# A change to a kernel

A Trainium2 kernel in raw Bass. Each change is traced through the code before it is run; then its result is given, and at the end why.

## The inputs

From the reference program:

~~~python
kernel_name = 'mk_flamingo_gated_d1_seqx_r8_d8fb70'
~~~

The reference program's inputs, by name, type and shape:

~~~text
x: float32 [8, 256, 128]
ctx_1024: float32 [8, 1601, 128]
g_xattn: float32 [1]
g_ffn: float32 [1]
L0_xattn_Wq: float32 [128, 128]
L0_xattn_Wkv: float32 [16, 128]
L0_xattn_Wc: float32 [128, 128]
L0_ffn_router_w: float32 [32, 128]
L0_ffn_router_bias: float32 [32]
L0_ffn_gate_w: float32 [32, 128, 128]
L0_ffn_up_w: float32 [32, 128, 128]
L0_ffn_down_w: float32 [32, 128, 128]
L0_ffn_sgate_w: float32 [512, 128]
L0_ffn_sup_w: float32 [512, 128]
L0_ffn_sdown_w: float32 [128, 512]
~~~

## The kernel

This version passes the check below. Parts that the changes do not touch are left out, as marked.

~~~python
import concourse.bass as bass
from concourse import mybir
from contextlib import ExitStack
F32, BF16, F16, U32 = mybir.dt.float32, mybir.dt.bfloat16, mybir.dt.float16, mybir.dt.uint32
ALU, ACT, AX = mybir.AluOpType, mybir.ActivationFunctionType, mybir.AxisListType
B, L, D, M = 8, 256, 128, 1601
H, DH = 16, 8
LT = L // 128
CHUNK = [401, 400, 400, 400]
CSTART = [0, 401, 801, 1201]
NSTACK = 48
EPS = 1e-5
NT = B * L // 128
E, K, HID = 32, 4, 128
SHC = 4
NDENSE = NT * K
ITEMS = NDENSE + E
PAIRS = ITEMS // 2
TABLE = E + NT + NT + 1 + NDENSE + 128 + 128
STAGES = 5
class Count:
    def __init__(self, per, const):
        self.per, self.const = per, const
    def __mul__(self, k):
        return Count(self.per * k, self.const * k)
    def __add__(self, k):
        return Count(self.per, self.const + k)
    def __sub__(self, k):
        return self + -k
class Step:
    def __init__(self, it, c):
        self.it, self.c = it, c
    def on(self, stage):
        return 0 <= self.c - stage < B if self.it is None else True
    def b(self, stage):
        return Count(2, self.c - stage)
    def half(self, stage):
        return Count(1, (self.c - stage) // 2)
    def par(self, stage):
        return (self.c - stage) % 2
    def value(self, count):
        if self.it is None:
            return count.const
        return self.it * count.per + count.const
    def wait(self, eng, sem, count):
        if self.it is None and count.const <= 0:
            return
        assert count.const > 0, (sem, count.const)
        eng.wait_ge(sem, self.value(count))
def build(nc, x, ctx_rows, ctx_t, wq_t, wk_rep, wv_t, wc_t, kmask, g_xattn, g_ffn, table, router_t, router_bias,
          gate_up_t, down_t, sgate_t, sup_t, sdown_t, out):
    ctx = ExitStack()
    with ctx:
        def sb(name, shape, dt=F32):
            return ctx.enter_context(nc.sbuf_tensor(name, shape, dt))
        def ps(name, shape, dt=F32):
            return ctx.enter_context(nc.psum_tensor(name, shape, dt))
        def sem(name):
            return ctx.enter_context(nc.semaphore(name))
        def sem2(name):
            return [sem(name + "0"), sem(name + "1")]
        q_scr = nc.dram_tensor("q_scr", (B, 3, DH, H, L), BF16).ap()
        att_scr = nc.dram_tensor("att_scr", (B, 4, 16, 1024), F32).ap()
        x2_scr = nc.dram_tensor("x2_scr", (B * L, D), F32).ap()
        y_scr = nc.dram_tensor("y_scr", (ITEMS, 128, D), F32).ap()
        ident = sb("ident", [128, 128])
# ... lines 67 to 124 left out
        at = 0
# ... lines 126 to 146 left out
        item_i = sb("item_i", [128, 2], U32)
        item_row = sb("item_row", [1, 2 * 128], U32)
# ... lines 149 to 152 left out
        xs_t = stacks[:, :].bitcast(F32)
        shared = wide[:, 0:2048].rearrange("p (t d) -> p t d", d=D)
        gathered = wide[:, 2048:4096].rearrange("p (b g d) -> p b g d", b=4, g=4)
        back = wide[:, 4096:6144].rearrange("p (b k d) -> p b k d", b=4, k=K)
        sel = back.rearrange("p b k d -> p (b k d)").rearrange("p (t k e) -> p t k e", t=NT, k=K)
        x_item = flat_probs[:, 0:512].rearrange("p (b w n) -> p b w n", b=2, w=2)
# ... lines 159 to 170 left out
        lg = ps("lg", [128, 2, 512])
        pv = ps("pv", [128, 512])
        misc = ps("misc", [128, 512])
# ... lines 174 to 192 left out
        NL, NA, NK_, NS_, NO = 6, 8, 4, 3, 4
        def passed(eng, st):
            if st.it is not None:
                eng.sem_inc(waits_passed, 1)
        class Chain:
            def __init__(self, eng, st, sm, stage, per):
                self.eng, self.st, self.sm, self.base, self.per, self.n = eng, st, sm, st.b(stage) * per, per, 0
            def link(self, ins, wait=True):
                self.n += 1
                ins.then_inc(self.sm, 1)
                if wait:
                    self.wait()
            def wait(self):
                self.st.wait(self.eng, self.sm, self.base + self.n)
                passed(self.eng, self.st)
            def end(self):
                assert self.n == self.per, self.n
        def dram_batch(ap, st, stage):
            return ap[bass.ds(st.value(st.b(stage)), 1)]
        def load_ctx(sp, st, stage):
            p = st.par(stage)
            st.wait(sp, score_done, st.b(stage) * 8 - 8)
            passed(sp, st)
            sp.dma_start(ctx_sb[:, p], dram_batch(ctx_t, st, stage).rearrange("o d m -> (o d) m")).then_inc(ctx_loaded[p], 16)
# ... lines 217 to 265 left out
        def pool_step(pool, st):
# ... lines 267 to 279 left out
            if st.on(1):
                for t in range(LT):
# ... lines 282 to 284 left out
                    nc.gpsimd.indirect_dma_start(
                        out=mem[:, t], out_offset=None, in_=ctx_rows,
                        in_offset=bass.IndirectOffsetOnAxis(ap=row_at[:, t], axis=0)).then_inc(mem_gathered[t], 16)
            if st.on(4):
                st.wait(pool, var2_ready, st.b(4) + 1)
                nc.gpsimd.tensor_tensor(rstd2[:, :], var_eps2[:, :], expo[:, :], ALU.pow).then_inc(rstd2_ready, 1)
            if st.on(0):
                p = st.par(0)
                st.wait(pool, q_ready, st.b(0) + 1)
                if st.it is None:
                    st.wait(pool, q_written[1 - p], Count(0, 48 * ((st.c + 1) // 2)) if p == 1 else Count(0, 48 * (st.c // 2)))
                else:
                    st.wait(pool, q_written[1 - p], (st.half(0) + p) * 48)
# ... lines 298 to 307 left out
        def score_tile(pe, st, t):
            p = st.par(1)
            for c, (at, n) in enumerate(zip(CSTART, CHUNK)):
                if t == 0:
                    st.wait(pe, max_reduced, st.b(3) * 16 + 12 + c + 1) if st.it is not None or st.c >= 3 else None
                    if st.it is None and st.c < 3:
                        st.wait(pe, score_copied, st.b(1) * 8 - 3 + c)
# ... lines 315 to 318 left out
                nc.tensor.matmul(ring[:, c, 0:n], q_t[:, p, 128 * t:128 * t + 128], ctx_sb[:, p, at:at + n],
                                 start=True, stop=True).then_inc(score_done, 1)
        def max_fill(pe, st, n):
            p = st.par(2)
# ... lines 323 to 342 left out
        def exp_fill(pe, st, n):
            p = st.par(3)
            c, j = n // 2, n % 2
            st.wait(pe, exp_done, st.b(3) * 16 + n - 1)
            nc.tensor.matmul(lg[:, n % 2], k_exp[:, p, 128 * j:128 * j + 128], q_exp[:, p, 512 * c:512 * c + 512],
                             start=True, stop=True).then_inc(exp_mm, 1)
        def pv_round(pe, st, r):
            p = st.par(3)
            st.wait(pe, kv_kept, st.b(3) * 2 + 2)
            st.wait(pe, exp_done, st.b(3) * 16 + 8 * r + 8)
            st.wait(pe, pv_copied, st.b(3) * 2 + r)
            for j in range(LT):
                for g in range(4):
                    c = 4 * r + g
                    last = nc.tensor.matmul(pv[32 * g:32 * g + 32], v_aug[:, p, j], probs[:, j, 512 * c:512 * c + 512],
                                            start=(j == 0), stop=(j == LT - 1))
            last.then_inc(pv_done, 1)
        def pe_step(pe, st):
# ... lines 361 to 370 left out
            if st.on(0):
                st.wait(pe, xn_ready, st.b(0) * LT + LT)
                st.wait(pe, shift_ready, st.b(3) * 2 + 2) if st.on(3) else None
                for t in range(LT):
                    last = nc.tensor.transpose(misc[:, 128 * t:128 * t + 128], xn[:, t], ident[:, :])
# ... lines 376 to 384 left out
            if st.on(0):
                st.wait(pe, xn_t_ready, st.b(0) + 1)
                nc.tensor.matmul(misc[:, 0:L], wq_sb[:, :], xn_t[:, :], start=True, stop=True).then_inc(q_done, 1)
            if st.on(3):
                p = st.par(3)
# ... lines 390 to 449 left out
        def copy_scores(act, st, t):
            if t == 0:
                st.wait(act, argmax_read, st.b(1) * LT - 1)
            else:
                st.wait(act, argmax_read, st.b(1) * LT)
            for c, (at, n) in enumerate(zip(CSTART, CHUNK)):
                st.wait(act, score_done, st.b(1) * 8 + 4 * t + c + 1)
                nc.scalar.copy(score_sb[:, t, at:at + n], ring[:, c, 0:n]).then_inc(score_copied, 1)
        def exp_tile(act, st, n):
            c, j = n // 2, n % 2
            st.wait(act, exp_mm, st.b(3) * 16 + n + 1)
            if n % 8 == 0:
                st.wait(act, pv_done, st.b(3) * 2 + n // 8 - 1)
            nc.scalar.activation(probs[:, j, 512 * c:512 * c + 512], lg[:, n % 2], ACT.Exp,
                                 scale=DH ** -0.5).then_inc(exp_done, 1)
        def act_step(act, st):
            if st.on(1):
                copy_scores(act, st, 0)
            if st.on(0):
                st.wait(act, xn_t_done, st.b(0) + 1)
                st.wait(act, q_done, st.b(0))
                nc.scalar.copy(xn_t[:, :], misc[:, 0:L]).then_inc(xn_t_ready, 1)
            if st.on(1):
                copy_scores(act, st, 1)
            if st.on(0):
# ... lines 475 to 477 left out
                st.wait(act, q_split, st.b(0) * 4 - 4)
                nc.scalar.copy(q_t[:, p], misc[:, 0:L]).then_inc(q_ready, 1)
            if st.on(3):
                for n in range(12):
                    exp_tile(act, st, n)
                st.wait(act, pv_done, st.b(3) * 2 + 1)
                st.wait(act, att_written, st.b(3) * 64)
                nc.scalar.copy(att_raw[:, 0], pv[:, :]).then_inc(pv_copied, 1)
            if st.on(4):
                st.wait(act, x2_t_done, st.b(4) + 1)
                nc.scalar.copy(x2_t[:, :], misc[:, 0:L]).then_inc(x2_t_ready, 1)
                nc.scalar.copy(x2_all[:, bass.ds(st.value(st.b(4) * L), L)], misc[:, 0:L]).then_inc(x2_t_ready, 1)
            if st.on(1):
                st.wait(act, mem_t_done, st.b(1) + 1)
                st.wait(act, kv_done, st.b(1))
                nc.scalar.copy(mem_t[:, :], misc[:, 0:L]).then_inc(mem_t_ready, 1)
            if st.on(3):
                for n in range(12, 16):
                    exp_tile(act, st, n)
            if st.on(3):
                st.wait(act, pv_done, st.b(3) * 2 + 2)
                nc.scalar.copy(att_raw[:, 1], pv[:, :]).then_inc(pv_copied, 1)
        def argmax_tile(dve, st, t, ch):
            st.wait(dve, score_copied, st.b(1) * 8 + 4 * t + 4)
            passed(dve, st)
            ch.link(nc.vector.max(top8[:, t], score_sb[:, t]))
            nc.vector.max_index(top_at[:, t], top8[:, t], score_sb[:, t]).then_inc(argmax_read, 1)
            st.wait(dve, argmax_read, st.b(1) * LT + t + 1)
            st.wait(dve, mem_gathered[t], st.b(1) * 16)
            passed(dve, st)
            nc.vector.tensor_tensor(row_at[:, t], top_at[:, t, 0:1], row_base[:, :], ALU.add).then_inc(row_ready, 1)
        def reduce_max(dve, st, n):
            p = st.par(2)
            t, hp = n // 8, n % 8
            st.wait(dve, max_done, st.b(2) * 16 + n + 1)
            nc.vector.tensor_reduce(row_max[:, p, t, 2 * hp:2 * hp + 2], ring[:, n % 4].rearrange("p (w m) -> p w m", w=2),
                                    AX.X, ALU.max).then_inc(max_reduced, 1)
        def dve_step(dve, st):
            if st.on(3):
                p = st.par(3)
                st.wait(dve, max_reduced, st.b(3) * 16 + 16)
                st.wait(dve, shift_t_done, st.b(3))
                nc.vector.tensor_scalar(neg_max[:, :], row_max[:, p], -1.0, None, ALU.mult).then_inc(neg_ready, 1)
            if st.on(0):
                p = st.par(0)
                ch = Chain(dve, st, dve_ln, 0, 2 * LT)
                xb = x_in[:, bass.ds(st.value(st.b(0) * LT), LT)]
                for t in range(LT):
                    ch.link(nc.vector.bn_stats(stats[:, t], xb[:, t]), wait=False)
                ch.wait()
                for t in range(LT):
                    ch.link(nc.vector.bn_aggr(mean_var[:, t], stats[:, t]), wait=False)
                ch.wait()
                ch.end()
                nc.vector.tensor_scalar(var_eps[:, :], mean_var[:, :, 1], EPS, None, ALU.add).then_inc(var_ready, 1)
                st.wait(dve, rstd_ready, st.b(0) + 1)
                st.wait(dve, xn_t_done, st.b(0))
# ... lines 535 to 537 left out
            if st.on(3):
                st.wait(dve, shift_t_done, st.b(3) + 1)
                st.wait(dve, shift_loaded, st.b(3) * 32)
                nc.vector.tensor_copy(shift_hi[:, :], misc[0:H, 0:L]).then_inc(shift_ready, 1)
                st.wait(dve, shift_ready, st.b(3) * 2 + 1)
                nc.vector.tensor_tensor(shift_lo[:, :], misc[0:H, 0:L], shift_hi[:, :], ALU.subtract).then_inc(shift_ready, 1)
            if st.on(1):
                argmax_ch = Chain(dve, st, dve_argmax, 1, LT)
# ... lines 546 to 555 left out
            if st.on(1):
                argmax_tile(dve, st, 1, argmax_ch)
                argmax_ch.end()
                st.wait(dve, row_ready, st.b(1) * LT + LT)
                nc.vector.tensor_scalar(row_base[:, :], row_base[:, :], float(M), None, ALU.add).then_inc(row_base_set, 1)
                st.wait(dve, row_base_set, st.b(1) + 2)
            for n in range(4, 16):
                if st.on(2):
                    reduce_max(dve, st, n)
                if n == 8 and st.on(4):
# ... lines 566 to 573 left out
                    for t in range(LT):
                        ch.link(nc.vector.bn_stats(stats2[:, t], xb[:, t]), wait=False)
                    ch.wait()
                    for t in range(LT):
                        ch.link(nc.vector.bn_aggr(mean_var2[:, t], stats2[:, t]), wait=False)
                    ch.wait()
                    ch.end()
                    nc.vector.tensor_scalar(var_eps2[:, :], mean_var2[:, :, 1], EPS, None, ALU.add).then_inc(var2_ready, 1)
                if n == 11 and st.on(4):
                    st.wait(dve, rstd2_ready, st.b(4) + 1)
# ... lines 584 to 592 left out
            if st.on(1):
# ... lines 594 to 597 left out
                st.wait(dve, kv_kept, st.b(1) * 2 - 2)
                nc.vector.tensor_copy(v_raw[:, p], misc[:, L:L + LT * DH].rearrange("p (j v) -> p j v", v=DH)).then_inc(v_ready, 1)
                ch.link(nc.vector.tensor_copy(k_work[:, 0], keys))
                ch.link(nc.vector.scalar_tensor_tensor(k_rest[:, :], k_work[:, 0], kmask_sb[:, 0:1], keys, ALU.mult, ALU.add))
# ... lines 602 to 604 left out
                nc.vector.scalar_tensor_tensor(k_max[:, p], k_work[:, 1], kmask_sb[:, 1:2], k_rest[:, :],
                                               ALU.mult, ALU.add).then_inc(k_ready, 1)
        def run(nc_engine, eng, step):
            for c in range(STAGES - 1):
                step(eng, Step(None, c))
            with eng.Fori(0, (B - STAGES + 1) // 2) as it:
                for u in range(2):
                    step(eng, Step(it, STAGES - 1 + u))
            for c in range(B, B + STAGES - 1):
                step(eng, Step(None, c))
        routed = sem("routed")
        exp_ready, mask_ready, rank_done, onehots_ready, slot_done = (
            sem("exp_ready"), sem("mask_ready"), sem("rank_done"), sem("onehots_ready"), sem("slot_done"))
        slot_ready, items_ready, items_loaded, pos_ready = sem("slot_ready"), sem("items_ready"), sem("items_loaded"), sem("pos_ready")
        sh_done, sh_silu, sh_hid, sh_out, sh_copied = sem("sh_done"), sem("sh_silu"), sem("sh_hid"), sem("sh_out"), sem("sh_copied")
        rows_gathered = [sem(f"rows_gathered{i}") for i in range(4)]
        xs_done, xs_copied = sem("xs_done"), sem("xs_copied")
        item_x, gu_done, silu_done, hid_ready = sem("item_x"), sem("gu_done"), sem("silu_done"), sem("hid_ready")
        hid_t_done, hid_t_ready, y_done, y_copied = sem("hid_t_done"), sem("hid_t_ready"), sem("y_done"), sem("y_copied")
        y_stored = [sem("y_stored0"), sem("y_stored1")]
        back_gathered = [sem(f"back_gathered{i}") for i in range(4)]
        mixed, result_ready, out_stored = sem("mixed"), sem("result_ready"), [sem(f"out_stored{i}") for i in range(4)]
        pad_zeroed = sem("pad_zeroed")
        token_named, pos_named = sem("token_named"), sem("pos_named")
        def bc(ap, axis, shape):
            return ap.unsqueeze(axis).broadcast_to(shape)
        def softmax_and_top(dve):
            n = [0]
            def step(ins):
                n[0] += 1
                ins.then_inc(routed, 1)
                dve.wait_ge(routed, n[0])
            top1, total, inv, four, inv4 = (small[:, i] for i in range(5))
            ex = onehot.rearrange("p t k e -> p (t k e)")[:, 0:NT * E].rearrange("p (t e) -> p t e", e=E)
            dve.wait_ge(logit_ready, B)
            step(nc.vector.tensor_reduce(top1, logits[:, :], AX.X, ALU.max))
            step(nc.vector.tensor_tensor(logits[:, :], logits[:, :], bc(top1, 2, [128, NT, E]), ALU.subtract))
            dve.wait_ge(exp_ready, 1)
# ... lines 643 to 645 left out
            for t in range(NT):
                ins = nc.vector.max(top_p[:, t], logits[:, t])
            step(ins)
            for t in range(NT):
# ... lines 650 to 671 left out
            def positions(base):
                step(nc.vector.tensor_tensor(ranks[:, :], lg[:, 0].rearrange("p (t e) -> p t e", e=E), bc(base, 1, [128, NT, E]), ALU.add))
                step(nc.vector.tensor_tensor(sel, onehot, bc(ranks[:, :], 2, [128, NT, K, E]), ALU.mult))
                step(nc.vector.tensor_reduce(pos[:, :], sel, AX.X, ALU.add))
# ... lines 676 to 680 left out
            for t in range(NT):
                for k in range(K):
                    nc.vector.tensor_scalar(onehot_g[:, t * K + k], rows_f16[:, 128:128 + NDENSE], pos_g[:, t, k:k + 1],
                                            token_no[:, t:t + 1], ALU.is_equal, ALU.mult)
                    nc.vector.tensor_scalar(onehot_r[:, t * K + k], rows_f16[:, 0:128], pos_r[:, t, k:k + 1],
                                            None, ALU.is_equal).then_inc(onehots_ready, 1)
            ended, no_e, g, at_tile, at_start, off = (item[:, c:c + 1] for c in range(6))
            cmp, hot = counts[:, 8], counts[:, 9]
# ... lines 689 to 699 left out
            step(nc.vector.tensor_copy(item_i[:, 0:1], no_e))
            nc.vector.tensor_copy(item_i[:, 1:2], off).then_inc(items_ready, 1)
            dve.wait_ge(slot_done, 1)
            nc.vector.tensor_copy(slot_token[:, :], misc[:, 0:NDENSE]).then_inc(slot_ready, 1)
            step(nc.vector.tensor_scalar(row_base_e, tile_at, 128.0, None, ALU.mult))
            positions(row_base_e)
# ... lines 706 to 719 left out
        def pe_shared(pe, n):
            for c in range(SHC):
                b = 2 * (c % 2)
                if isinstance(n, int):
                    if 4 * n + c >= 2:
                        pe.wait_ge(sh_hid, 4 * n + c - 1)
                else:
                    pe.wait_ge(sh_hid, n * 4 + (c - 1))
                xs = x2_all[:, bass.ds(n * 512, 512)]
                nc.tensor.matmul(ring[:, b], sgate_sb[:, c], xs, start=True, stop=True)
                nc.tensor.matmul(ring[:, b + 1], sup_sb[:, c], xs, start=True, stop=True).then_inc(sh_done, 1)
            pe.wait_ge(sh_hid, n * 4 + 4)
            if not isinstance(n, int) or n:
                pe.wait_ge(sh_copied, n)
            for t in range(4):
                for c in range(SHC):
                    last = nc.tensor.matmul(pv[:, 128 * t:128 * t + 128], hid_s[:, c, 128 * t:128 * t + 128], sdown_sb[:, c],
                                            start=(c == 0), stop=(c == SHC - 1))
            last.then_inc(sh_out, 1)
        def act_shared(act, n):
            for c in range(SHC):
                act.wait_ge(sh_done, n * 4 + (c + 1))
                if isinstance(n, int):
                    if 4 * n + c >= 2:
                        act.wait_ge(sh_hid, 4 * n + c - 1)
                else:
                    act.wait_ge(sh_hid, n * 4 + (c - 1))
                nc.scalar.activation(silu_s[:, c % 2], ring[:, 2 * (c % 2)], ACT.Silu).then_inc(sh_silu, 1)
            act.wait_ge(sh_out, n + 1)
            nc.scalar.copy(shared.rearrange("p t d -> p (t d)")[:, bass.ds(n * 512, 512)], pv[:, :]).then_inc(sh_copied, 1)
        def dve_shared(dve, n):
            for c in range(SHC):
                dve.wait_ge(sh_silu, n * 4 + (c + 1))
                if (not isinstance(n, int) or n) and c == 0:
                    dve.wait_ge(sh_out, n)
                nc.vector.tensor_tensor(hid_s[:, c], silu_s[:, c % 2], ring[:, 2 * (c % 2) + 1], ALU.mult).then_inc(sh_hid, 1)
        def pe_xs(pe, n, u, first):
            pe.wait_ge(rows_gathered[u], (n - u) * 16 + 64)
            if not first or u >= 2:
                pe.wait_ge(xs_copied, n - 1)
            for g in range(4):
                last = nc.tensor.transpose(lg[:, u % 2, 128 * g:128 * g + 128], gathered[:, u, g], ident[:, :])
            last.then_inc(xs_done, 1)
        def act_xs(act, n, u):
            act.wait_ge(xs_done, n + 1)
            nc.scalar.copy(xs_t[:, bass.ds(n * 512, 512)], lg[:, u % 2]).then_inc(xs_copied, 1)
        def pool_rows(pool, n, u, first):
            if not first:
                pool.wait_ge(xs_done, n - 3)
                pool.sem_inc(waits_passed, 1)
            nc.gpsimd.tensor_copy(token_now[:, u], slot_token[:, bass.ds(n * 4, 4)]).then_inc(token_named, 1)
            pool.wait_ge(token_named, n + 1)
            if not first:
                pool.sem_inc(waits_passed, 1)
            for g in range(4):
                nc.gpsimd.indirect_dma_start(
                    out=gathered[:, u, g], out_offset=None, in_=x2_scr,
                    in_offset=bass.IndirectOffsetOnAxis(ap=token_now[:, u, g:g + 1], axis=0)).then_inc(rows_gathered[u], 16)
        def item_value(eng, q, w, c, top):
            return eng.value_load(item_row[0:1, bass.ds(q * 4 + (2 * w + c), 1)], min_val=0, max_val=top)
        def pe_gate_up(pe, q, b, first):
            pe.wait_ge(item_x, q + 1)
            if not first:
                pe.wait_ge(hid_ready, q - 1)
            for w in range(2):
                e = item_value(pe, q, w, 0, E - 1)
                last = nc.tensor.matmul(ring[:, b, 256 * w:256 * w + 256], x_item[:, b, w], gu_sb[:, bass.ds(e, 1)].rearrange("p o n -> p (o n)"),
                                        start=True, stop=True)
            last.then_inc(gu_done, 1)
        def pe_transpose_hid(pe, q, b, first):
            pe.wait_ge(hid_ready, q + 1)
            if not first:
                pe.wait_ge(hid_t_ready, q - 1)
            for w in range(2):
                last = nc.tensor.transpose(ring[:, 2 + b, 128 * w:128 * w + 128], hid[:, b, w], ident[:, :])
            last.then_inc(hid_t_done, 1)
        def pe_down(pe, q, b, first):
            pe.wait_ge(hid_t_ready, q + 1)
            if not first:
                pe.wait_ge(y_copied, q - 1)
            for w in range(2):
                e = item_value(pe, q, w, 0, E - 1)
                last = nc.tensor.matmul(lg[:, b, 128 * w:128 * w + 128], hid_t[:, b, w], down_sb[:, bass.ds(e, 1)].rearrange("p o n -> p (o n)"),
                                        start=True, stop=True)
            last.then_inc(y_done, 1)
        def dve_item_x(dve, q, b, first):
            if not first:
                dve.wait_ge(gu_done, q - 1)
            for w in range(2):
                off = item_value(dve, q, w, 1, NDENSE * 128)
                last = nc.vector.tensor_copy(x_item[:, b, w], xs_t[:, bass.ds(off, 128)])
            last.then_inc(item_x, 1)
        def dve_hid(dve, q, b, first):
            dve.wait_ge(silu_done, q + 1)
            if not first:
                dve.wait_ge(hid_t_done, q - 1)
            nc.vector.tensor_tensor(hid[:, b], silu_e[:, b], ring[:, b].rearrange("p (w c n) -> p w c n", w=2, c=2)[:, :, 1],
                                    ALU.mult).then_inc(hid_ready, 1)
        def act_silu(act, q, b, first):
            act.wait_ge(gu_done, q + 1)
            if not first:
                act.wait_ge(hid_ready, q - 1)
            nc.scalar.activation(silu_e[:, b], ring[:, b].rearrange("p (w c n) -> p w c n", w=2, c=2)[:, :, 0],
                                 ACT.Silu).then_inc(silu_done, 1)
        def act_hid_t(act, q, b, first):
            act.wait_ge(hid_t_done, q + 1)
            if not first:
                act.wait_ge(y_done, q - 1)
            nc.scalar.copy(hid_t[:, b].rearrange("p w n -> p (w n)"), ring[:, 2 + b, 0:256]).then_inc(hid_t_ready, 1)
        def act_y(act, q, b, first):
            act.wait_ge(y_done, q + 1)
            if not first:
                act.wait_ge(y_stored[b], q * 8 - 8 * b)
            nc.scalar.copy(y_sb[:, b].rearrange("p w n -> p (w n)"), lg[:, b, 0:256]).then_inc(y_copied, 1)
        def sp_y(sp, q, b):
            sp.wait_ge(y_copied, q + 1)
            if not isinstance(q, int):
                sp.sem_inc(waits_passed, 1)
            sp.dma_start(y_scr[bass.ds(q * 2, 2)].rearrange("w p d -> p w d"), y_sb[:, b]).then_inc(y_stored[b], 16)
        def pairs(eng, parts):
            deepest = max(lag for _, lag in parts)
            head = 2 + deepest + deepest % 2
            for s in range(head):
                for f, lag in parts:
                    if s - lag >= 0:
                        f(eng, s - lag, (s - lag) % 2, s - lag < 2)
            with eng.Fori(0, (PAIRS - head) // 2) as it:
                for u in range(2):
                    for f, lag in parts:
                        f(eng, it * 2 + (head + u - lag), (head + u - lag) % 2, False)
            for s in range(PAIRS, PAIRS + deepest):
                for f, lag in parts:
                    if s - lag < PAIRS:
                        f(eng, s - lag, (s - lag) % 2, False)
        def pool_back(pool, n, u, first):
            if not first:
                pool.wait_ge(mixed, n * 4 - 12)
                pool.sem_inc(waits_passed, 1)
            nc.gpsimd.tensor_copy(pos_now[:, u], pos_i[:, 0].rearrange("p t k -> p (t k)")[:, bass.ds(n * K, K)]).then_inc(pos_named, 1)
            pool.wait_ge(pos_named, n + 1)
            if not first:
                pool.sem_inc(waits_passed, 1)
            for k in range(K):
                nc.gpsimd.indirect_dma_start(
                    out=back[:, u, k], out_offset=None, in_=y_scr.rearrange("g p d -> (g p) d"),
                    in_offset=bass.IndirectOffsetOnAxis(ap=pos_now[:, u, k:k + 1], axis=0)).then_inc(back_gathered[u], 16)
        def dve_mix(dve, n, u, first):
            dve.wait_ge(back_gathered[u], (n - u) * 16 + 64)
            if not first:
                dve.wait_ge(out_stored[u], (n - u) * 4)
            for k in range(K):
                acc = shared[:, bass.ds(n, 1)] if k == 0 else mix[:, u].unsqueeze(1)
                nc.vector.scalar_tensor_tensor(mix[:, u].unsqueeze(1), back[:, u, k].unsqueeze(1),
                                               weight[:, bass.ds(n, 1), k:k + 1].rearrange("p a b -> p (a b)"),
                                               acc, ALU.mult, ALU.add).then_inc(mixed, 1)
                dve.wait_ge(mixed, n * 4 + (k + 1))
            nc.vector.scalar_tensor_tensor(result[:, u].unsqueeze(1), mix[:, u].unsqueeze(1), tgf[:, :],
                                           x_in[:, bass.ds(n, 1)], ALU.mult, ALU.add).then_inc(result_ready, 1)
        def sp_out(sp, n, u):
            sp.wait_ge(result_ready, n + 1)
            if not isinstance(n, int):
                sp.sem_inc(waits_passed, 1)
            sp.dma_start(out.rearrange("b (t p) d -> p (b t) d", p=128)[:, bass.ds(n, 1)].rearrange("p o d -> p (o d)"),
                         result[:, u]).then_inc(out_stored[u], 16)
        def quads(eng, f, first_arg=True):
            for u in range(4):
                f(eng, u, u, True) if first_arg else f(eng, u, u)
            with eng.Fori(1, NT // 4) as it:
                for u in range(4):
                    f(eng, it * 4 + u, u, False) if first_arg else f(eng, it * 4 + u, u)
        block = ctx.enter_context(nc.Block())
        @block.sync
        def _(sp):
            for dst, src in ((wq_sb, wq_t), (wkr_sb, wk_rep), (wv_sb, wv_t), (wc_sb, wc_t), (kmask_sb, kmask),
                             (router_sb, router_t)):
                sp.dma_start(dst[:, :], src).then_inc(consts_loaded, 16)
            for dst, src in ((gx, g_xattn), (gf, g_ffn), (bias_sb, router_bias)):
                sp.dma_start(dst[:, :], src.rearrange("(o a) -> o a", o=1).broadcast_to([128, dst.shape[1]])).then_inc(consts_loaded, 16)
            for b in range(B):
                sp.dma_start(x_in[:, b * LT:(b + 1) * LT], x[b].rearrange("(t p) d -> p t d", p=128)).then_inc(x_loaded, 16)
            run(nc.sync, sp, sp_step)
            sp.wait_ge(items_ready, 1)
            sp.dma_start(item_row[:, :], item_i[:, :]).then_inc(items_loaded, 16)
            pairs(sp, [(lambda e, q, b, first: sp_y(e, q, b), 0)])
            quads(sp, sp_out, False)
            for b in range(2):
                sp.wait_ge(y_stored[b], 16 * PAIRS // 2)
            sp.wait_ge(x2_stored, 16 * B + 1)
            for u in range(4):
                sp.wait_ge(out_stored[u], 16 * NT // 4)
        @block.gpsimd
        def _(pool):
            nc.gpsimd.memset(ident[:, :], 0.0).then_inc(ident_ready, 1)
            pool.wait_ge(ident_ready, 1)
            nc.gpsimd.affine_select(out=ident[:, :], in_=ident[:, :], compare_op=ALU.not_equal, fill=1.0, base=0,
                                    pattern=[[-1, 128]], channel_multiplier=1).then_inc(ident_ready, 1)
            nc.gpsimd.memset(expo[:, :], -0.5).then_inc(presets, 1)
            nc.gpsimd.memset(k_exp[:, :], 1.0).then_inc(presets, 1)
            nc.gpsimd.memset(v_aug[:, :], 0.0).then_inc(presets, 1)
            pool.wait_ge(presets, 3)
            nc.gpsimd.memset(v_aug[:, :, :, DH:16], 1.0).then_inc(presets, 1)
            nc.gpsimd.memset(xs_t[:, NDENSE * 128:NDENSE * 128 + 128], 0.0).then_inc(pad_zeroed, 1)
            pool.wait_ge(presets, 4)
            run(nc.gpsimd, pool, pool_step)
            pool.wait_ge(x2_stored, 16 * B + 1)
            pool.wait_ge(slot_ready, 1)
            quads(pool, pool_rows)
            pool.wait_ge(pos_ready, 1)
            for b in range(2):
                pool.wait_ge(y_stored[b], 16 * PAIRS // 2)
            quads(pool, pool_back)
        @block.scalar
        def _(act):
            act.dma_start(tab[:, :], table).then_inc(ffn_loaded, 16)
            act.dma_start(sgate_sb[:, :], sgate_t.rearrange("d (c h) -> d c h", c=SHC)).then_inc(ffn_loaded, 16)
            act.dma_start(sup_sb[:, :], sup_t.rearrange("d (c h) -> d c h", c=SHC)).then_inc(ffn_loaded, 16)
            act.dma_start(sdown_sb[:, :], sdown_t.rearrange("(c h) d -> h c d", c=SHC)).then_inc(ffn_loaded, 16)
            act.dma_start(gu_sb[:, :], gate_up_t).then_inc(ffn_loaded, 16)
            act.dma_start(down_sb[:, :], down_t).then_inc(ffn_loaded, 16)
            act.wait_ge(consts_loaded, 144)
            nc.scalar.activation(tgx[:, :], gx[:, :], ACT.Tanh).then_inc(tanh_ready, 1)
            nc.scalar.activation(tgf[:, :], gf[:, :], ACT.Tanh).then_inc(tanh_ready, 1)
            run(nc.scalar, act, act_step)
            act.wait_ge(routed, 2)
            nc.scalar.activation(logits[:, :], logits[:, :], ACT.Exp).then_inc(exp_ready, 1)
            act_shared(act, 0)
            with act.Fori(1, NT // 4) as it:
                act_shared(act, it)
            for u in range(4):
                act_xs(act, u, u)
            with act.Fori(1, NDENSE // 16) as it:
                for u in range(4):
                    act_xs(act, it * 4 + u, u)
            pairs(act, [(act_y, 2), (act_hid_t, 1), (act_silu, 0)])
        @block.tensor
        def _(pe):
            pe.wait_ge(ident_ready, 2)
            pe.wait_ge(presets, 4)
            pe.wait_ge(consts_loaded, 144)
            run(nc.tensor, pe, pe_step)
            pe_route(pe)
            pe.wait_ge(ffn_loaded, 96)
            pe_shared(pe, 0)
            with pe.Fori(1, NT // 4) as it:
                pe_shared(pe, it)
            for u in range(4):
                pe_xs(pe, u, u, True)
            with pe.Fori(1, NDENSE // 16) as it:
                for u in range(4):
                    pe_xs(pe, it * 4 + u, u, False)
            pe.wait_ge(items_loaded, 16)
            pe.wait_ge(xs_copied, NDENSE // 4)
            pairs(pe, [(pe_down, 2), (pe_transpose_hid, 1), (pe_gate_up, 0)])
        @block.vector
        def _(dve):
            nc.vector.memset(row_base[:, :], 0).then_inc(row_base_set, 1)
            nc.vector.memset(x2[:, :], 0.0).then_inc(x2_stored, 1)
            nc.vector.memset(ones_bf[:, :], 1.0)
            dve.wait_ge(ffn_loaded, 96)
            nc.vector.tensor_copy(tri_bf[:, :], triangle)
            nc.vector.tensor_copy(rows_f16[:, 0:128], row_no)
            nc.vector.tensor_copy(rows_f16[:, 128:128 + NDENSE], dense_no)
            dve.wait_ge(row_base_set, 1)
            dve.wait_ge(consts_loaded, 144)
            dve.wait_ge(tanh_ready, 2)
            dve.wait_ge(x_loaded, B * 16)
            run(nc.vector, dve, dve_step)
            softmax_and_top(dve)
            dve_shared(dve, 0)
            with dve.Fori(1, NT // 4) as it:
                dve_shared(dve, it)
            dve.wait_ge(xs_copied, NDENSE // 4)
            dve.wait_ge(pad_zeroed, 1)
            dve.wait_ge(items_loaded, 16)
            pairs(dve, [(dve_item_x, 0), (dve_hid, 0)])
            dve.wait_ge(sh_copied, NT // 4)
            quads(dve, dve_mix)
def kernel(**inp):
    import numpy as np
    import concourse.bacc as bacc
    from concourse.bass_utils import run_bass_kernel_spmd
    f = {k: np.ascontiguousarray(v) for k, v in inp.items()}
    ctx_in = f["ctx_1024"]
    wkv = f["L0_xattn_Wkv"]
    order = [8 * (8 * r + 2 * j + w) + dd for j in range(4) for dd in range(DH) for r in range(2) for w in range(2)]
    mask = np.zeros((NSTACK, 2), np.float32)
    mask[24:, 0] = -1.0
    mask[40:, 1] = -1.0
    part = np.arange(128, dtype=np.float32)[:, None]
    def row(n, scale=1):
        return np.tile(np.arange(n, dtype=np.float32) * scale, (128, 1))
    table = np.concatenate([row(E), row(NT, 128), row(NT, 128) + part, part, row(NDENSE), row(128),
                            np.triu(np.ones((128, 128), np.float32), 1)], 1)
    gate, up, down = (f["L0_ffn_" + n] for n in ("gate_w", "up_w", "down_w"))
    arrays = {
        "x": f["x"], "ctx_rows": ctx_in.reshape(B * M, D), "ctx_t": ctx_in.transpose(0, 2, 1), "wq_t": f["L0_xattn_Wq"].T,
        "wk_rep": np.tile(wkv[0:DH].T, (1, 6)), "wv_t": wkv[DH:].T, "wc_t": f["L0_xattn_Wc"].T[order],
        "kmask": mask, "g_xattn": f["g_xattn"], "g_ffn": f["g_ffn"], "table": table,
        "router_t": f["L0_ffn_router_w"].T, "router_bias": f["L0_ffn_router_bias"],
        "gate_up_t": np.concatenate([gate, up], 1).transpose(2, 0, 1), "down_t": down.transpose(2, 0, 1),
        "sgate_t": f["L0_ffn_sgate_w"].T, "sup_t": f["L0_ffn_sup_w"].T, "sdown_t": f["L0_ffn_sdown_w"].T,
    }
    arrays = {k: np.ascontiguousarray(v) for k, v in arrays.items()}
    nc = bacc.Bacc("TRN2", target_bir_lowering=False, num_devices=1)
    args = [nc.dram_tensor("in_" + k, v.shape, mybir.dt.from_np(v.dtype), kind="ExternalInput").ap() for k, v in arrays.items()]
    out = nc.dram_tensor("out", (B, L, D), F32, kind="ExternalOutput").ap()
    build(nc, *args, out)
    r = run_bass_kernel_spmd(nc, [{"in_" + k: v for k, v in arrays.items()}], core_ids=[0])
    return r.results[0]["out"]
~~~

## The check

Each version is built for the chip and then run in the instruction-level simulator with its race detector on. The run must end, and the outputs must be finite and agree with the reference within bounds. A version can fail by a data race, a semaphore race, a deadlock, NaN or inf, wrong values, a read of memory that it has not written, or a refusal by the build. The simulator fills memory that was never written with NaN and refuses most reads of bytes that still belong to an earlier tile.

## Change 1, to the kernel above

~~~diff
--- before.py
+++ after.py
@@ -625,6 +625,7 @@
         back_gathered = [sem(f"back_gathered{i}") for i in range(4)]
         mixed, result_ready, out_stored = sem("mixed"), sem("result_ready"), [sem(f"out_stored{i}") for i in range(4)]
         pad_zeroed = sem("pad_zeroed")
+        xs_bank = [pv, misc]
         token_named, pos_named = sem("token_named"), sem("pos_named")
         def bc(ap, axis, shape):
             return ap.unsqueeze(axis).broadcast_to(shape)
@@ -754,18 +755,18 @@
                     dve.wait_ge(sh_out, n)
                 nc.vector.tensor_tensor(hid_s[:, c], silu_s[:, c % 2], ring[:, 2 * (c % 2) + 1], ALU.mult).then_inc(sh_hid, 1)
         def pe_xs(pe, n, u, first):
-            pe.wait_ge(rows_gathered[u], (n - u) * 16 + 64)
-            if not first or u >= 2:
+            pe.wait_ge(rows_gathered[u], (n - u) * 32 + 64)
+            if not first:
                 pe.wait_ge(xs_copied, n - 1)
             for g in range(4):
-                last = nc.tensor.transpose(lg[:, u % 2, 128 * g:128 * g + 128], gathered[:, u, g], ident[:, :])
+                last = nc.tensor.transpose(xs_bank[u][:, 128 * g:128 * g + 128], gathered[:, u, g], ident[:, :])
             last.then_inc(xs_done, 1)
-        def act_xs(act, n, u):
+        def act_xs(act, n, u, first):
             act.wait_ge(xs_done, n + 1)
-            nc.scalar.copy(xs_t[:, bass.ds(n * 512, 512)], lg[:, u % 2]).then_inc(xs_copied, 1)
+            nc.scalar.copy(xs_t[:, bass.ds(n * 512, 512)], xs_bank[u][:, :]).then_inc(xs_copied, 1)
         def pool_rows(pool, n, u, first):
             if not first:
-                pool.wait_ge(xs_done, n - 3)
+                pool.wait_ge(xs_done, n - 1)
                 pool.sem_inc(waits_passed, 1)
             nc.gpsimd.tensor_copy(token_now[:, u], slot_token[:, bass.ds(n * 4, 4)]).then_inc(token_named, 1)
             pool.wait_ge(token_named, n + 1)
@@ -775,82 +776,103 @@
                 nc.gpsimd.indirect_dma_start(
                     out=gathered[:, u, g], out_offset=None, in_=x2_scr,
                     in_offset=bass.IndirectOffsetOnAxis(ap=token_now[:, u, g:g + 1], axis=0)).then_inc(rows_gathered[u], 16)
-        def item_value(eng, q, w, c, top):
-            return eng.value_load(item_row[0:1, bass.ds(q * 4 + (2 * w + c), 1)], min_val=0, max_val=top)
-        def pe_gate_up(pe, q, b, first):
+        def item_values(engine, at, n, c, top):
+            _, values = nc.values_load_multi_w_load_instructions(
+                item_row[0:1, bass.ds(at + 128 * c, n)], engines=[engine], min_val=0, max_val=top,
+                skip_runtime_bounds_check_because="VectorE has clamped them to the table's range")
+            return values
+        def pe_gate_up(pe, q, b, first, experts):
             pe.wait_ge(item_x, q + 1)
             if not first:
                 pe.wait_ge(hid_ready, q - 1)
             for w in range(2):
-                e = item_value(pe, q, w, 0, E - 1)
+                e = experts[w]
                 last = nc.tensor.matmul(ring[:, b, 256 * w:256 * w + 256], x_item[:, b, w], gu_sb[:, bass.ds(e, 1)].rearrange("p o n -> p (o n)"),
                                         start=True, stop=True)
             last.then_inc(gu_done, 1)
-        def pe_transpose_hid(pe, q, b, first):
+        def pe_transpose_hid(pe, q, b, first, experts):
             pe.wait_ge(hid_ready, q + 1)
             if not first:
                 pe.wait_ge(hid_t_ready, q - 1)
             for w in range(2):
                 last = nc.tensor.transpose(ring[:, 2 + b, 128 * w:128 * w + 128], hid[:, b, w], ident[:, :])
             last.then_inc(hid_t_done, 1)
-        def pe_down(pe, q, b, first):
+        def pe_down(pe, q, b, first, experts):
             pe.wait_ge(hid_t_ready, q + 1)
             if not first:
                 pe.wait_ge(y_copied, q - 1)
             for w in range(2):
-                e = item_value(pe, q, w, 0, E - 1)
+                e = experts[w]
                 last = nc.tensor.matmul(lg[:, b, 128 * w:128 * w + 128], hid_t[:, b, w], down_sb[:, bass.ds(e, 1)].rearrange("p o n -> p (o n)"),
                                         start=True, stop=True)
             last.then_inc(y_done, 1)
-        def dve_item_x(dve, q, b, first):
+        def dve_item_x(dve, q, b, first, rows):
             if not first:
                 dve.wait_ge(gu_done, q - 1)
             for w in range(2):
-                off = item_value(dve, q, w, 1, NDENSE * 128)
-                last = nc.vector.tensor_copy(x_item[:, b, w], xs_t[:, bass.ds(off, 128)])
+                last = nc.vector.tensor_copy(x_item[:, b, w], xs_t[:, bass.ds(rows[w], 128)])
             last.then_inc(item_x, 1)
-        def dve_hid(dve, q, b, first):
+        def dve_hid(dve, q, b, first, _):
             dve.wait_ge(silu_done, q + 1)
             if not first:
                 dve.wait_ge(hid_t_done, q - 1)
             nc.vector.tensor_tensor(hid[:, b], silu_e[:, b], ring[:, b].rearrange("p (w c n) -> p w c n", w=2, c=2)[:, :, 1],
                                     ALU.mult).then_inc(hid_ready, 1)
-        def act_silu(act, q, b, first):
+        def act_silu(act, q, b, first, _):
             act.wait_ge(gu_done, q + 1)
             if not first:
                 act.wait_ge(hid_ready, q - 1)
             nc.scalar.activation(silu_e[:, b], ring[:, b].rearrange("p (w c n) -> p w c n", w=2, c=2)[:, :, 0],
                                  ACT.Silu).then_inc(silu_done, 1)
-        def act_hid_t(act, q, b, first):
+        def act_hid_t(act, q, b, first, _):
             act.wait_ge(hid_t_done, q + 1)
             if not first:
                 act.wait_ge(y_done, q - 1)
             nc.scalar.copy(hid_t[:, b].rearrange("p w n -> p (w n)"), ring[:, 2 + b, 0:256]).then_inc(hid_t_ready, 1)
-        def act_y(act, q, b, first):
+        def act_y(act, q, b, first, _):
             act.wait_ge(y_done, q + 1)
             if not first:
                 act.wait_ge(y_stored[b], q * 8 - 8 * b)
             nc.scalar.copy(y_sb[:, b].rearrange("p w n -> p (w n)"), lg[:, b, 0:256]).then_inc(y_copied, 1)
-        def sp_y(sp, q, b):
+        def sp_y(sp, q, b, first, _):
             sp.wait_ge(y_copied, q + 1)
             if not isinstance(q, int):
                 sp.sem_inc(waits_passed, 1)
             sp.dma_start(y_scr[bass.ds(q * 2, 2)].rearrange("w p d -> p w d"), y_sb[:, b]).then_inc(y_stored[b], 16)
-        def pairs(eng, parts):
-            deepest = max(lag for _, lag in parts)
-            head = 2 + deepest + deepest % 2
-            for s in range(head):
-                for f, lag in parts:
-                    if s - lag >= 0:
-                        f(eng, s - lag, (s - lag) % 2, s - lag < 2)
-            with eng.Fori(0, (PAIRS - head) // 2) as it:
-                for u in range(2):
+        def run_items(eng, parts, engine=None, column=0, top=0, group=None, chase=False):
+            back = max(lag for _, lag in parts)
+            def turn(j, groups, wait):
+                start, peeled = (0, True) if isinstance(j, int) and j == 0 else (2 * back, False)
+                values = item_values(engine, j * 8 - start, 8 + start, column, top) if engine else None
+                for s in range(4):
+                    if wait:
+                        eng.wait_ge(xs_copied, j * 2 + (s // 2 + 1))
                     for f, lag in parts:
-                        f(eng, it * 2 + (head + u - lag), (head + u - lag) % 2, False)
-            for s in range(PAIRS, PAIRS + deepest):
-                for f, lag in parts:
-                    if s - lag < PAIRS:
-                        f(eng, s - lag, (s - lag) % 2, False)
+                        if peeled and s < lag:
+                            continue
+                        at = start + 2 * (s - lag)
+                        f(eng, j * 4 + (s - lag), (s - lag) % 2, peeled and s - lag < 2, values[at:at + 2] if engine else None)
+                    if groups and s % 2:
+                        group(eng, j * 2 + (2 + s // 2), s // 2, False)
+            if group:
+                group(eng, 0, 0, True)
+                group(eng, 1, 1, True)
+            turn(0, group, chase)
+            last_group_turn = (NDENSE // 4 - 2) // 2
+            last_chase_turn = NDENSE // 8
+            split = last_group_turn if group else last_chase_turn if chase else PAIRS // 4
+            with eng.Fori(1, split) as j:
+                turn(j, group, chase)
+            if split < PAIRS // 4:
+                with eng.Fori(split, PAIRS // 4) as j:
+                    turn(j, None, False)
+            if back:
+                values = item_values(engine, ITEMS - 2 * back, 2 * back, column, top) if engine else None
+                for s in range(back):
+                    for f, lag in parts:
+                        if s < lag:
+                            at = 2 * back + 2 * (s - lag)
+                            f(eng, PAIRS + s - lag, (s - lag) % 2, False, values[at:at + 2] if engine else None)
         def pool_back(pool, n, u, first):
             if not first:
                 pool.wait_ge(mixed, n * 4 - 12)
@@ -899,8 +921,9 @@
                 sp.dma_start(x_in[:, b * LT:(b + 1) * LT], x[b].rearrange("(t p) d -> p t d", p=128)).then_inc(x_loaded, 16)
             run(nc.sync, sp, sp_step)
             sp.wait_ge(items_ready, 1)
-            sp.dma_start(item_row[:, :], item_i[:, :]).then_inc(items_loaded, 16)
-            pairs(sp, [(lambda e, q, b, first: sp_y(e, q, b), 0)])
+            sp.dma_start(item_row[0:1, 0:128], item_i[:, 0:1]).then_inc(items_loaded, 16)
+            sp.dma_start(item_row[0:1, 128:256], item_i[:, 1:2]).then_inc(items_loaded, 16)
+            run_items(sp, [(sp_y, 0)])
             quads(sp, sp_out, False)
             for b in range(2):
                 sp.wait_ge(y_stored[b], 16 * PAIRS // 2)
@@ -923,7 +946,11 @@
             run(nc.gpsimd, pool, pool_step)
             pool.wait_ge(x2_stored, 16 * B + 1)
             pool.wait_ge(slot_ready, 1)
-            quads(pool, pool_rows)
+            for u in range(2):
+                pool_rows(pool, u, u, True)
+            with pool.Fori(1, NDENSE // 8) as it:
+                for u in range(2):
+                    pool_rows(pool, it * 2 + u, u, False)
             pool.wait_ge(pos_ready, 1)
             for b in range(2):
                 pool.wait_ge(y_stored[b], 16 * PAIRS // 2)
@@ -945,12 +972,7 @@
             act_shared(act, 0)
             with act.Fori(1, NT // 4) as it:
                 act_shared(act, it)
-            for u in range(4):
-                act_xs(act, u, u)
-            with act.Fori(1, NDENSE // 16) as it:
-                for u in range(4):
-                    act_xs(act, it * 4 + u, u)
-            pairs(act, [(act_y, 2), (act_hid_t, 1), (act_silu, 0)])
+            run_items(act, [(act_silu, 0), (act_hid_t, 1), (act_y, 2)], group=act_xs)
         @block.tensor
         def _(pe):
             pe.wait_ge(ident_ready, 2)
@@ -962,14 +984,9 @@
             pe_shared(pe, 0)
             with pe.Fori(1, NT // 4) as it:
                 pe_shared(pe, it)
-            for u in range(4):
-                pe_xs(pe, u, u, True)
-            with pe.Fori(1, NDENSE // 16) as it:
-                for u in range(4):
-                    pe_xs(pe, it * 4 + u, u, False)
-            pe.wait_ge(items_loaded, 16)
-            pe.wait_ge(xs_copied, NDENSE // 4)
-            pairs(pe, [(pe_down, 2), (pe_transpose_hid, 1), (pe_gate_up, 0)])
+            pe.wait_ge(sh_copied, NT // 4)
+            pe.wait_ge(items_loaded, 32)
+            run_items(pe, [(pe_gate_up, 0), (pe_transpose_hid, 1), (pe_down, 2)], mybir.EngineType.PE, 0, E - 1, group=pe_xs)
         @block.vector
         def _(dve):
             nc.vector.memset(row_base[:, :], 0).then_inc(row_base_set, 1)
@@ -988,10 +1005,9 @@
             dve_shared(dve, 0)
             with dve.Fori(1, NT // 4) as it:
                 dve_shared(dve, it)
-            dve.wait_ge(xs_copied, NDENSE // 4)
             dve.wait_ge(pad_zeroed, 1)
-            dve.wait_ge(items_loaded, 16)
-            pairs(dve, [(dve_item_x, 0), (dve_hid, 0)])
+            dve.wait_ge(items_loaded, 32)
+            run_items(dve, [(dve_hid, 2), (dve_item_x, 0)], mybir.EngineType.DVE, 1, NDENSE * 128, chase=True)
             dve.wait_ge(sh_copied, NT // 4)
             quads(dve, dve_mix)
 def kernel(**inp):
~~~

### Trace

1. Hunks in order.
 - `xs_bank = [pv, misc]` is added.
 - `pe_xs`/`act_xs` move from `lg` to `xs_bank[u]`. The wait on `rows_gathered` becomes `(n - u) * 32 + 64`, and `act_xs` gains `first`.
 - `pool_rows` waits on `xs_done` for `n - 1`, using `gathered` slots 0 and 1.
 - `item_value` becomes `item_values`, several values at `at + 128 * c`.
 - Item functions take a values argument.
 - `pairs` becomes `run_items`, with peeled turn, loops, tail, `group` and `chase`.
 - SP issues two DMAs into `item_row`. `items_loaded` is awaited at 32.
 - Pool issues two groups, then `Fori(1, NDENSE // 8)`.
 - PE gains `wait_ge(sh_copied, NT // 4)`. PE and DVE lose `xs_copied` >= 16.
 - DVE order becomes `(dve_hid, 2), (dve_item_x, 0)`.

2. Constants: NT = 16, NDENSE = 64, ITEMS = 96, PAIRS = 48. There are 16 groups of 512 columns. Pool issues 2 + 7*2 = 16. PE and ACT issue groups 0 and 1, then 2 and 3 in turn 0, then `Fori(1, 7)`: j=1 gives 4 and 5, j=6 gives 14 and 15. The total is 16. The slot `s // 2` equals n % 2 each time.

3. Is `rows_gathered` counted right? Each group adds 4*16 = 64. For n=0 and 1 the wait is 64; n=2 waits 128; n=15, u=1 waits 14*32+64 = 512 = 8*64. Each count is exact. Pool reissues slot u for n only after `xs_done` >= n-1, which means group n-2 was transposed, and that transpose followed its full 64. Two rounds never mix on the semaphore, and neither `gathered` nor `token_now` is overwritten early.

4. Are the new banks free? `pv` is last read by `act_shared`, four copies counted by `sh_copied`. PE waits for 4 before any group. `misc` holds the slot tokens read by `tensor_copy(slot_token[:, :], misc[:, 0:NDENSE])`, which raises `slot_ready`; Pool waits for it before gathering, and PE waits for the gather. Later routing uses of `misc`, if any, are in left-out lines of `softmax_and_top` and `pe_route`, both entirely ahead of `dve_shared` and `pe_shared` on their queues. PE has then seen `sh_copied` >= 4, hence every `sh_hid`, which later DVE instructions raise. ScalarE and VectorE queues are strict FIFO, as the Trainium skill's PSUM page states.

5. Does a transpose meet an ACT read in one bank? `pe_xs` for n >= 2 waits `xs_copied` >= n-1: group n-2, the last user of that bank. Groups 0 and 1 use different banks. The Trainium skill's PSUM page makes bank × quadrant the unit to guard; `pv` and `misc` are each 512 fp32, a full bank, and no item function touches them.

6. `lg` goes to `pe_down` only. Its earlier reader `positions` ran on DVE before `dve_shared`, so it is ordered as in step 4. Removing PE's `xs_copied` >= 16 loses nothing for `lg`, because no group writes there now. PE does not read `xs_t` either.

7. Item table. The old row was interleaved; now column 0 lies at 0:128 and column 1 at 128:256, each from `item_i[:, c:c+1]`, 128 elements on both sides. The `no_e` copy is finished by `step` before the `off` copy raises `items_ready`, so SP's single wait covers both. Two DMAs give 32, the full sum, so neither can be missing.

8. Value indices. Turn 0 on PE loads items 0..7; `at = 2 * (s - lag)`, so down at s=2 uses 0, pair 0. In turn j, start = 4 and items 8j-4..8j+7 are loaded; s=0, lag 2 gives at=0, item 8j-4, pair 4j-2. Correct. At j=11 the load ends at item 95; in column 1 it ends at element 223 of 256. Tail: loads 92..95; s=0 lag 1 at=2, pair 47; s=0 lag 2 at=0, pair 46; s=1 lag 2 at=2, pair 47. DVE's tail runs `dve_hid` for 46 and 47. The loops cover turns 1..11: `Fori(1,7)` plus `Fori(7,12)`, or 8 as the split on DVE, or 12 with no second loop on SP.

9. Buffer parity: `(s - lag) % 2` is nonnegative in Python and equals q % 2 because 4j is even. `first` is true only for q = 0, 1. The double-buffer waits are intact: `x_item` by `gu_done` q-1, ring b by `hid_ready` q-1, `hid` by `hid_t_done` q-1, ring 2+b by `hid_t_ready` q-1, `hid_t` by `y_done` q-1, `lg` b by `y_copied` q-1, `y_sb` by q*8-8b.

10. Does the chase read rows too early? At pair q the wait is `q//2 + 1` groups, so 4*(q//2+1) tiles: q=0 gives 4 tiles, q=1 gives 4 and needs items 2, 3; q=31 waits 16. With dense starts and per-expert tiles rounded up, item n starts at or below 128n and ends at or below 128(n+1). Pair q=1 then ends by 512, exactly the covered columns. There are at least 64 used items since 8192 rows are spread over ceilings, so padding items come at q >= 32, after all 16 groups. The formulas filling `off` and the clamp are partly left out; printed `tile_at`, ITEMS = NDENSE + E and NDENSE*128 agree with this. `pad_zeroed` is still awaited.

11. Could the engines deadlock, since DVE's chase wait stands before `dve_hid`? PE slot q runs gate_up(q), transpose(q-1), down(q-2). Transpose(q-1) needs hid(q-1), in DVE slot q+1, behind `xs_copied` >= (q+1)//2 + 1.
 - q=1: needs 2; groups 0 and 1 precede turn 0. Met.
 - q=3: needs 3, group 2, issued by PE and ACT after slot 1. ACT slot 1 needs silu(1), hid_t(0), none behind PE slot 3.
 - q=27: needs 15, group 14, after slot 25; met.
 - q=30: needs 16, group 15, after slot 27. Met.
 In general the required group follows slot q-2 for odd q.

12. Among the remaining edges at slot q: silu(q) needs hid(q-2), DVE slot q; hid(q-2) needs silu(q-2). item_x(q) needs gate_up(q-2). down(q-2) needs hid_t(q-2), ACT slot q-1. y(q-2) needs down(q-2) and SP's store of y(q-4). Group n needs only the copy of n-2 and a gather, which Pool may issue once n-2 is transposed. Every edge points backward or to an earlier part of the same slot; no cycle results.

13. New overlap: groups 1..15 run beside items. They touch `gathered` 0,1, `token_now`, `xs_t`, `pv` and `misc`; items touch `x_item`, `silu_e`, `hid`, `hid_t`, `y_sb`. `x_item` is in `flat_probs`. The declarations of the others are left out, so an alias with `gathered` cannot be excluded or asserted. The first item writes come after `xs_copied` >= 1, which follows all shared work.

14. Legality: transposes write fp32 to PSUM and ScalarE reads it; 12 values per turn occupy registers. The Trainium skill does not say how many are available. No printed line shows a refusal.

15. Nothing found reaches a failure. The riskiest access is DVE's read of `xs_t` at `rows[w]` while ACT fills later groups; `eng.wait_ge(xs_copied, j * 2 + (s // 2 + 1))` closes it with zero slack at odd q. Residual doubt lies in register pressure and unseen aliases. The forecast is a pass.

Verdict before the run: it passes the check (chance of passing: 82 in 100).

### Result

The version passed the check.

## Why change 1 passed

A near version failed with a data race:

~~~text
PsumBankConflict: PSUM bank conflict (core 0): Activation READ(pv) and the earlier PE WRITE(pv) both use PSUM bank 6, partitions 0-31, and nothing orders them: the earlier instruction is PE instruction #900 and engine Activation is only synchronized with PE instructions through #896.
Prior Instruction I-3240 :  PE Matmult out=[dt.float32@pv_set+384:[[512, 128], [1, 128]]] in=[dt.float32@ident_set:[[128, 128], [1, 128]], dt.float32@wide_set+2432:[[6404, 128], [1, 128]]] start_tensor_calc=True stop_tensor_calc=True is_transpose=True tile_size=(128, 128) tile_position=(0, 0)  update:S[xs_done]++1
[cut]
~~~

From that version to this one:

~~~diff
--- before.py
+++ after.py
@@ -985,4 +985,5 @@
             with pe.Fori(1, NT // 4) as it:
                 pe_shared(pe, it)
+            pe.wait_ge(sh_copied, NT // 4)
             pe.wait_ge(items_loaded, 32)
             run_items(pe, [(pe_gate_up, 0), (pe_transpose_hid, 1), (pe_down, 2)], mybir.EngineType.PE, 0, E - 1, group=pe_xs)
~~~

The fragile place is bank `pv`. Change 1 moves the even groups' transposes there from `lg`, while `act_shared` still copies the last shared output out of `pv`. Inside `pe_shared`, `pe.wait_ge(sh_copied, n)` at n=3 asks only for 3, so the fourth copy is unordered with what PE issues next. `pe.wait_ge(sh_copied, NT // 4)` asks for all 4.

The near version lacks that line. Its message names a PE transpose into `pv_set+384` reading `wide_set+2432`: that is 2048+384, slot u=0, g=3. PE #900 is the fourth transpose if #896 is the last shared matmul, the last PE instruction ScalarE had waited for. The ScalarE read is then likely the n=3 copy into `shared`. `rows_gathered` and `items_loaded` do not depend on that copy.

The rule comes from the message and the PSUM page of the Trainium skill: two engines on one bank × quadrant must be ordered. On a chip the page gives `PSUM_COLLISION` and bad read data; a transpose landing first would also replace the sums (not run). Before the change, groups wrote `lg`, so `pv` had no later PE writer and needed no such wait.

The trace in hindsight. The forecast was right. Step 4 decided it: "PE waits for 4 before any group" names the line that the near version lacks.

Step 12 is false in "Every edge points backward or to an earlier part of the same slot": transpose(q-1) in PE slot q needs hid(q-1) from DVE slot q+1, a forward edge that step 11 itself states. No cycle follows: for odd q, that DVE slot needs groups through (q+1)/2, issued after slot q-2.

Steps 4, 10 and 13 rested partly on left-out lines: uses of `misc`, how `off` is filled, and aliases. Step 14 left register count open. The pass settles that the build accepts it and that no fault arose there in the simulator.

To carry over. When a PSUM bank is given to a new PE writer, check that PE waits for the last copy out of its former use, directly or through another engine's wait; a wait inside the earlier loop that trails by one round does not by itself cover the final read.
